# A change to a kernel

A Trainium2 kernel in raw Bass. Each change is traced through the code before it is run; then its result is given, and at the end why.

## The inputs

From the reference program:

~~~python
kernel_name = 'mk_gnn_resnorm_d4_gnn_r8_927f0b'
~~~

The reference program's inputs, by name, type and shape:

~~~text
x: float32 [12500, 64]
src: int32 [200000]
dst: int32 [200000]
edge_attr_64: float32 [200000, 64]
L0_gnn_W: float32 [64, 256]
L0_gnn_att_src: float32 [4, 64]
L0_gnn_att_dst: float32 [4, 64]
L0_gnn_bias: float32 [256]
L0_gnn_Wl: float32 [256, 64]
L0_gnn_bl: float32 [64]
L2_gnn_We_w: float32 [64, 64]
L2_gnn_We_b: float32 [64]
L2_gnn_eps: float32 [1, 1]
L2_gnn_W1: float32 [64, 128]
L2_gnn_b1: float32 [128]
L2_gnn_W2: float32 [128, 64]
L2_gnn_b2: float32 [64]
L3_gnn_Wl1: float32 [128, 64]
L3_gnn_bl1: float32 [128]
L3_gnn_Wr1: float32 [128, 64]
L3_gnn_Wl2: float32 [32, 128]
L3_gnn_bl2: float32 [32]
L3_gnn_Wr2: float32 [32, 128]
L3_gnn_Wl3: float32 [128, 32]
L3_gnn_bl3: float32 [128]
L3_gnn_Wr3: float32 [128, 32]
L3_gnn_Wl4: float32 [64, 128]
L3_gnn_bl4: float32 [64]
L3_gnn_Wr4: float32 [64, 128]
~~~

## The kernel

This version passes the check below. Parts that the changes do not touch are left out, as marked.

~~~python
import math
from contextlib import ExitStack
import concourse.bass as bass
from concourse import mybir
F32 = mybir.dt.float32
BF16 = mybir.dt.bfloat16
F16 = mybir.dt.float16
I16 = mybir.dt.int16
I32 = mybir.dt.int32
ALU = mybir.AluOpType
ACT = mybir.ActivationFunctionType
X_AXIS = mybir.AxisListType.X
P = 128
N_NODES = 12500
N_EDGES = 200000
D = 64
H = 4
HID = 128
LAT = 32
TILES = -(-N_NODES // P)
TAIL = N_NODES - (TILES - 1) * P
NPAD = TILES * P
C = 4
GE = P * C
SLOTS = 8
ROUNDS = -(-N_EDGES // (GE * SLOTS))
GROUPS = ROUNDS * SLOTS
FULL_GROUPS = N_EDGES // GE
EDGE_TAIL_P = (N_EDGES - FULL_GROUPS * GE) // C
TB = 7
BLOCKS = TILES // TB
HALF = TB * P // 2
NEG_SLOPE = 0.2
SCORE_RANGE = 16.0
FAR = -3e38
LN_EPS = 1e-5
GATW = H * D + H + 1
GAT_ROW = D + H
PAIRS = BLOCKS // 2
KT = 49
STEPS = KT // TB
CHUNK = 8
CHUNKS = KT * P // CHUNK
PER_TILE = P // CHUNK
WIDE_ROW = TILES * CHUNK
COLS = GROUPS * C
ROUND_COLS = SLOTS * C
TURN_SHARE = (1 << 16) // TB + 1
PIECES = [14, 14, 14, 7] * 2
PIECE_AT = [sum(PIECES[:j]) for j in range(len(PIECES))]
SRC_HALF = TILES // 2
UNIT = (TILES + 1) * LAT
assert STEPS * TB == KT and 2 * STEPS == BLOCKS and sum(PIECES) == TILES and WIDE_ROW % 2 == 0
assert PAIRS * 2 * TB == TILES and SLOTS % 4 == 0 and SLOTS & (SLOTS - 1) == 0 and (N_EDGES - FULL_GROUPS * GE) % C == 0
class Chain:
    def __init__(self, eng, sem):
        self.eng, self.sem, self.base, self.it, self.per, self.n = eng, sem, 0, 0, 0, 0
    def loop(self, it, per):
        if self.per == 0:
            self.base += self.n
        self.it, self.per, self.n = it, per, 0
    def __call__(self, ins):
        self.n += 1
        ins.then_inc(self.sem, 1)
        self.eng.wait_ge(self.sem, (self.base + self.n) if self.per == 0 else self.it * self.per + (self.base + self.n))
    def start(self, it, per):
        self.base, self.it, self.per, self.n = per, it, per, 0
    def close(self, trips):
        assert self.n == self.per, (self.n, self.per)
        self.base += trips * self.per
        self.it, self.per, self.n = 0, 0, 0
def build(nc, x, edge_attr, src_r, dst_r, dst_b, src_c, dst_c, w, out):
    ctx = ExitStack()
    with ctx:
        def sb(name, shape, dt=F32):
            return ctx.enter_context(nc.sbuf_tensor(name, shape, dt))
        def sem(name):
            return ctx.enter_context(nc.semaphore(name))
# ... lines 79 to 87 left out
        slots_free = {parts: sem(f"slots_free_{parts}") for parts in (1, 3)}
        gathered = {parts: [sem(f"gathered_{parts}_{s}") for s in range(SLOTS)] for parts in (1, 3)}
        for ps in passes:
            dt = F32 if ps["parts"] == 1 else BF16
            ps["table"] = nc.dram_tensor(f"table_{ps['name']}", (NPAD, ps["row"]), dt, kind="Internal").ap()
# ... lines 93 to 97 left out
            else:
                ps["nodes"] = nc.dram_tensor(f"nodes_{ps['name']}", (P, TILES * ps["row"]), BF16, kind="Internal").ap()
        counts = nc.dram_tensor("counts", (KT, P, TILES * P), BF16, kind="Internal").ap()
        ranges = nc.dram_tensor("ranges", (P, TB * 2), I32, kind="Internal").ap()
        STORING = ["gat", "gine", "sage1", "sage2", "sage3"]
# ... lines 103 to 105 left out
        step_sem = {key: sem(key) for key in step_users}
        def block_count(key, name, b):
            return b + (step_users[key].index(name) * BLOCKS + 1)
        tables_before, xp_before, stored = [], [], PAIRS
        for k, ps in enumerate(passes):
# ... lines 111 to 126 left out
        idx_loaded = [sem(f"idx_loaded_{s}") for s in range(SLOTS)]
# ... lines 128 to 150 left out
        X = sb("X", [P, TILES, D])
        ARENA = sb("ARENA", [P, 33602])
        taken = [0]
        def arena(cols, shape=None, dt=F32, at=None):
            if at is None:
                at, taken[0] = taken[0], taken[0] + cols
            assert at + cols <= 33602
            ap = ARENA[:, at:at + cols]
            return ap if dt is F32 else ap.bitcast(dt)
        ACC = arena(TILES * GATW)
        DEG = sb("DEG", [P, TILES])
        RDEG = sb("RDEG", [P, TILES])
        DST = sb("DST", [P, (GROUPS + 1) * C])
        NODE = sb("NODE", [P, TILES])
        TBASE = sb("TBASE", [P, TILES])
        COL = sb("COL", [P, P])
        BEHIND = sb("BEHIND", [P, 1])
        IDENT = sb("IDENT", [P, P])
        ZEROS = sb("ZEROS", [P, GATW], BF16)
        ZERO = ZEROS[:, 0:P]
        SPAN = sb("SPAN", [P, GROUPS + 1, 2], I32)
        SCHED = sb("SCHED", [P, BLOCKS + 2], I32)
        idx = sb("idx", [P, SLOTS, C], I32)
# ... lines 174 to 179 left out
        ONE = sb("ONE", [P, 1])
# ... lines 181 to 185 left out
        VALS = arena(TILES * 3 * H, dt=BF16).rearrange("p (t q k) -> p t q k", t=TILES, q=3)
        ASRC = arena(TILES * 2 * H).rearrange("p (t k) -> p t k", t=TILES)
        WSELF = arena(TILES * H).rearrange("p (t h) -> p t h", t=TILES)
        XP_AT, RING_AT, SLOTS_AT, INDEX_AT = 4 * UNIT, 4 * UNIT + 9408, 4 * UNIT + 9408 + 6272, 4 * UNIT + 9408 + 6272 + 4096
        XP_flat = arena(9408, dt=BF16, at=XP_AT)
        RING = arena(6272, dt=BF16, at=RING_AT).rearrange("p (b v) -> p b v", b=TILES)
        SRC16 = arena((COLS + ROUND_COLS) // 2, dt=I16, at=INDEX_AT)
        taken[0] = 0
        STAGE = arena(TILES * P, dt=BF16)
        MARKS = arena(8 * 512, dt=BF16)
# ... lines 196 to 198 left out
        KEY, AKEY = KEY_pad[:, 0:COLS], AKEY_pad[:, 0:COLS]
        BASES = arena(CHUNKS)
        RANGES = arena(P * TB * 2, dt=I32)
        dst_raw, src_raw, src_rows = arena(COLS, dt=I32), arena(COLS, dt=I32), arena(COLS, dt=I32)
        ends = arena(2 * COLS).rearrange("p (a j) -> p a j", a=2)
        FIRSTS, UPTO = arena(TB), arena(TB)
# ... lines 205 to 209 left out
        DSUM = sb("DSUM", [P, 2, 2 * D])
        MOST = sb("MOST", [P, 2])
        FLAG = sb("FLAG", [P, 1])
        HOTS = sb("HOTS", [P, 2])
        HOTS_I = sb("HOTS_I", [P, 2], I32)
        LASTS = sb("LASTS", [P, BLOCKS])
        TARGETS = sb("TARGETS", [P, STEPS + 1])
        INFO = sb("INFO", [P, 2], I32)
        GAINS = sb("GAINS", [P, STEPS], I32)
        rangev = sb("rangev", [P, 2 * H])
        WIDE = sb("WIDE", [P, 1], I32)
# ... lines 221 to 223 left out
        for k, ps in enumerate(passes):
# ... lines 225 to 244 left out
        def early(rows, cols):
            at = used[0]
            used[0] += cols
            return ACC[0:rows, at:at + cols]
        TOP = early(P, TILES * H).rearrange("p (t h) -> p t h", t=TILES)
# ... lines 250 to 252 left out
        W = early(D, H * D)
# ... lines 254 to 256 left out
        BD = early(P, 2 * P).rearrange("p (a k) -> p a k", a=2)
# ... lines 258 to 265 left out
        MST = sb("MST", [P, 2, D])
        CV = sb("CV", [P, D])
# ... lines 268 to 271 left out
        W2 = sb("W2", [P, D])
        b2 = sb("b2", [P, D])
        S1, S2 = sb("S1", [P, HID]), sb("S2", [HID, 2 * LAT])
        S3, S4 = sb("S3", [2 * LAT, HID]), sb("S4", [HID, 2 * D])
        sb1, sb2 = sb("sb1", [P, 1]), sb("sb2", [P, LAT])
        sb3, sb4 = sb("sb3", [P, 1]), sb("sb4", [P, D])
        hid = bigT[:, TB * P:2 * TB * P]
        def psum(name, cols):
            return ctx.enter_context(nc.psum_tensor(name, [P, cols], F32))
        ps_turn = psum("ps_turn", 2048)
        ps_hid = ps_turn[:, 0:1024]
        ps_dense = [ps_turn[:, 1024:1536], ps_turn[:, 1536:2048]]
        ps_out = psum("ps_out", 1024)
        ps_pair = psum("ps_pair", 1024)
        ps_agg = ps_pair[:, 0:512]
        ps_sums = [ps_out[:, 0:512], ps_agg[:, :], ps_out[:, 512:1024]]
        ps_exp_all = ps_pair[:, 512:1024]
        ps_gat = ps_exp_all[:, 64:64 + TB * D]
        ps_exp = ps_exp_all[:, 0:C * 2 * H].rearrange("p (c k) -> p c k", c=C)
        def units(lo, cols):
            return ARENA[:, lo * UNIT:lo * UNIT + (TILES + 1) * cols].rearrange("p (t k) -> p t k", k=cols)
        acc_of = [ACC[:, :].rearrange("p (t k) -> p t k", k=GATW)] + [
            units({"dev": 0, "gine": 0, "sage1": 0, "sage2": 3, "sage3": 1, "sage4": 0}[ps["name"]], ps["n"]) for ps in passes[1:]]
        Q2, Z, Q4 = units(2, LAT), units(0, LAT), units(2, D)
        const_loads = [
# ... lines 297 to 319 left out
        N_CONST = 16 * len(const_loads)
        block = ctx.enter_context(nc.Block())
        def upper_halves(ap):
            dims = ["a", "b", "c", "d"][:len(ap.shape) - 1]
            lead = " ".join(dims[:-1] + [""]) if len(dims) > 1 else ""
            last = dims[-1]
            axes = f"p {lead}"
            return ap.bitcast(BF16).rearrange(f"{axes}({last} two) -> {axes}{last} two", two=2)[(slice(None),) * len(ap.shape) + (1,)]
        def parts_of(n):
            return big[:, 0:n], big[:, TB * 2 * D:TB * 2 * D + n], tmp_flat[:, 2 * TB * D:2 * TB * D + n]
        def wide(eng):
            return eng.value_load(WIDE[0:1, 0:1], min_val=0, max_val=1)
        def settle(eng):
            eng.sem_inc(waits_passed, 1)
        def load_span(eng, regs, g):
            eng.reg_load(regs, SPAN[0:1, bass.ds(g, 1), :].rearrange("p a b -> p (a b)"))
        def load_spans(eng, spans, s, g):
            if s % 4 == 0:
                for q in range(2):
                    eng.reg_mov(spans[5][q], spans[3][q])
                eng.reg_load([reg for pair in spans[0:5] for reg in pair], SPAN[0:1, bass.ds(g, 5), :].rearrange("p a b -> p (a b)"))
        def this_span(eng, spans, s):
            return span(eng, spans[s % 4])
        def next_span(eng, spans, s):
            return span(eng, spans[s % 4 + 1])
        def last_span(eng, spans, s):
            return span(eng, spans[s % 4 - 1 if s % 4 else 5])
        def span(eng, regs):
            return (eng.snap(regs[0], min_val=0, max_val=TILES - 1), eng.snap(regs[1], min_val=1, max_val=TILES))
        def pieces_before(k, j):
            halves = len(PIECES) // 2
            return sum({"dev": 2 * KT if j < halves else 0}.get(p["name"], KT) for p in passes[1:k] if p["parts"] == 3)
        def units_before(k):
            return sum((4 if p["name"] == "dev" else 2) * KT for p in passes[1:k] if p["parts"] == 3)
        def pieces_of(k, half):
            both = range(len(PIECES))
            if passes[k]["name"] == "dev":
                return both[2 * half:2 * half + 2]
            return both[half * len(PIECES) // 2:(half + 1) * len(PIECES) // 2]
        def load_four(eng, spans, s, g):
            if s % 4 == 0:
                eng.reg_load([reg for pair in spans[0:4] for reg in pair], SPAN[0:1, bass.ds(g, 4), :].rearrange("p a b -> p (a b)"))
            return span(eng, spans[s % 4])
        def turn_registers(eng, name):
            return [eng.alloc_register(f"{name}_{q}") for q in ("turn_gain", "turn_share", "turn_base", "turn_first", "turn_upto")]
        def begin_turns(eng, turns):
            eng.reg_mov(turns[4], 0)
        def begin_step(eng, turns, b):
            gain, share, base, _, upto = turns
            eng.reg_load([gain], GAINS[0:1, bass.ds(b, 1)])
            eng.reg_mov(share, 0)
            eng.reg_mov(base, upto)
        def cold_rounds(eng, turns, r0, cold_round):
            gain, share, base, first, upto = turns
            eng.reg_mov(first, upto)
            eng.reg_add(share, share, gain)
            eng.reg_alu(upto, share, 16, ALU.arith_shift_right)
            eng.reg_add(upto, upto, base)
            first, upto = eng.snap(first, min_val=0, max_val=ROUNDS), eng.snap(upto, min_val=0, max_val=ROUNDS)
            with eng.If(first < upto):
                with eng.Fori(first, upto) as l:
                    cold_round(nc.s_assert_within(l + r0, 0, ROUNDS - 1, skip_runtime_bounds_check_because="upto <= ROUNDS - r0"))
# ... lines 382 to 397 left out
        def late_half(eng, b, late):
            with eng.If(b > 0):
                late(nc.s_assert_within(b - 1, 0, BLOCKS - 1, skip_runtime_bounds_check_because="b > 0"))
        @block.sync
        def _(sp):
            for dst, src in const_loads:
                sp.dma_start(dst, src).then_inc(loaded, 16)
            def feed(k):
                ps = passes[k]
                order = full_order[k]
                def load_dst(s, g):
                    sp.wait_ge(dstb_free, g + 1)
                    sp.dma_start(dstb[:, s % 2, :], dst_b[bass.ds(g, 1), :].rearrange("a e -> (a e)").partition_broadcast(P)).then_inc(dstb_loaded[s % 2], 16)
                def one(i, s, edges):
                    g = i * SLOTS + s
                    sp.wait_ge(ps["slots_free"], g + (order * GROUPS + 1))
                    sp.dma_start(idx[:, s, :], src_r[:, bass.ds(g * C, C)]).then_inc(idx_loaded[s], 16)
                    if ps["name"] == "gat":
                        load_dst(s + 1, g + 1)
                    if ps["name"] == "gine":
                        if not edges:
                            sp.sem_inc(edges_loaded[s], 16)
                        else:
                            sp.dma_start(ps["buf"][0:edges, s, :, D:2 * D],
                                         edge_attr[bass.ds(g * GE, edges * C), :].rearrange("(p c) d -> p c d", c=C)).then_inc(edges_loaded[s], 16)
                if ps["name"] == "gat":
                    load_dst(0, 0)
                if ps["name"] != "gine":
                    with sp.Fori(0, ROUNDS) as i:
                        for s in range(SLOTS):
                            one(i, s, P)
                else:
                    with sp.Fori(0, ROUNDS - 1) as i:
                        for s in range(SLOTS):
                            one(i, s, P)
                    for s in range(SLOTS):
                        g = (ROUNDS - 1) * SLOTS + s
                        one(ROUNDS - 1, s, P if g < FULL_GROUPS else EDGE_TAIL_P if g == FULL_GROUPS else 0)
            def build_sync(sp):
                sp.wait_ge(arena_open, 1)
                sp.dma_start(dst_raw, dst_c).then_inc(raw_loaded, 16)
                sp.dma_start(src_raw, src_c).then_inc(raw_loaded, 16)
                sp.dma_start(src_rows, src_r).then_inc(raw_loaded, 16)
                sp.wait_ge(ranges_in, 1)
                sp.dma_start(ranges, range_ends_i.rearrange("p m a -> p (m a)")).then_inc(ranges_stored, 16)
# ... lines 443 to 456 left out
            def load_piece(j, t, before):
                sp.wait_ge(piece_used[j], t + (before + 1))
                settle(sp)
                return lambda at: sp.dma_start(RING[:, PIECE_AT[j]:PIECE_AT[j] + PIECES[j], :],
                                               counts[bass.ds(t, 1), :, at * P:(at + PIECES[j]) * P].rearrange("a p (b v) -> p (a b) v", b=PIECES[j])
                                               ).then_inc(piece_loaded[j], 16)
# ... lines 463 to 480 left out
                def load_nodes(e, c):
                    sp.wait_ge(table_done, e * (16 * per) + 16 * (before + per))
                    settle(sp)
                    sp.dma_start(XP_flat[:, bass.ds(c * (TB * row), TB * row)], ps["nodes"][:, bass.ds(c * (TB * row), TB * row)]).then_inc(xp_loaded, 16)
# ... lines 485 to 501 left out
            with sp.If(wide(sp) > 0):
                with sp.Fori(0, GROUPS) as g:
                    sp.wait_ge(max_free, g + 1)
                    sp.dma_start(idx[:, 0, :], src_r[:, bass.ds(g * C, C)]).then_inc(max_loaded, 16)
                    sp.dma_start(dstb[:, 0, :], dst_b[bass.ds(g, 1), :].rearrange("a e -> (a e)").partition_broadcast(P)).then_inc(max_loaded, 16)
            feed(0)
# ... lines 508 to 514 left out
        def _(pool):
            pool.iota(COL[:, :], [[1, P]], base=0, channel_multiplier=0, allow_small_or_imprecise_dtypes=True).then_inc(consts_ready, 1)
            pool.iota(TBASE[:, :], [[P, TILES]], base=0, channel_multiplier=0, allow_small_or_imprecise_dtypes=True).then_inc(consts_ready, 1)
            pool.iota(NODE[:, :], [[P, TILES]], base=0, channel_multiplier=1, allow_small_or_imprecise_dtypes=True).then_inc(consts_ready, 1)
            pool.iota(BEHIND[:, :], [[1, 1]], base=TB, channel_multiplier=TB, allow_small_or_imprecise_dtypes=True).then_inc(consts_ready, 1)
            pool.memset(IDENT[:, :], 0.0).then_inc(consts_ready, 1)
            pool.wait_ge(consts_ready, 5)
            pool.affine_select(out=IDENT[:, :], in_=IDENT[:, :], compare_op=ALU.not_equal, fill=1.0, base=0,
                               pattern=[[-1, P]], channel_multiplier=1).then_inc(consts_ready, 1)
            pool.wait_ge(span_in, 1)
            pool.iota(big[:, 0:GROUPS], [[1, GROUPS]], base=0, channel_multiplier=0, allow_small_or_imprecise_dtypes=True).then_inc(group_numbers, 1)
            pool.partition_all_reduce(extreme[:, :, :].rearrange("p a g -> p (a g)"), extreme[:, :, :].rearrange("p a g -> p (a g)"),
                                      P, bass.bass_isa.ReduceOp.max).then_inc(span_red, 1)
# ... lines 528 to 531 left out
            with pool.If(wide(pool) > 0):
                with pool.Fori(0, GROUPS) as g:
                    pool.wait_ge(max_loaded, g * 32 + 32)
                    settle(pool)
                    for c in range(C):
                        pool.indirect_dma_start(passes[0]["buf"][:, 0, c, :], None, passes[0]["table"][:, :],
                                                bass.IndirectOffsetOnAxis(idx[:, 0, c:c + 1], 0)).then_inc(max_gathered, 16)
            def gather(ps, s):
                for c in range(C):
                    pool.indirect_dma_start(ps["buf"][:, s, c, 0:ps["row"]], None, ps["table"][:, :],
                                            bass.IndirectOffsetOnAxis(idx[:, s, c:c + 1], 0)).then_inc(ps["gathered"][s], 16)
            def gather_all(k):
                ps, order = passes[k], full_order[k]
                pool.wait_ge(table_done, 16 * tables_before[k])
                with pool.Fori(0, ROUNDS) as i:
                    for s in range(SLOTS):
                        pool.wait_ge(ps["slots_free"], i * SLOTS + (order * GROUPS + s + 1))
                        pool.wait_ge(idx_loaded[s], i * 16 + (order * ROUNDS * 16 + 16))
                        settle(pool)
                        gather(ps, s)
            def gather_cold(k):
                ps = passes[k]
                pool.wait_ge(table_done, 16 * tables_before[k])
                with pool.Fori(0, pool.value_load(INFO[0:1, 1:2], min_val=1, max_val=ROUNDS)) as i:
                    for s in range(SLOTS):
                        pool.reg_add(taken_slots, taken_slots, 1)
                        pool.wait_ge(ps["slots_free"], pool.snap(taken_slots, min_val=1, max_val=8 * GROUPS))
                        settle(pool)
                        gather(ps, s)
                pool.reg_add(taken_slots, taken_slots, SLOTS - 1)
            def build_pool():
                pool.wait_ge(arena_open, 1)
                pool.iota(spare[0], [[1, COLS]], base=0, channel_multiplier=0, allow_small_or_imprecise_dtypes=True).then_inc(build_numbers, 1)
                pool.iota(iota_f, [[1, WIDE_ROW]], base=0, channel_multiplier=0, allow_small_or_imprecise_dtypes=True).then_inc(build_numbers, 1)
                pool.iota(BASES, [[WIDE_ROW, CHUNKS]], base=0, channel_multiplier=0, allow_small_or_imprecise_dtypes=True).then_inc(build_numbers, 1)
                pool.iota(FIRSTS, [[CHUNK, TB]], base=0, channel_multiplier=CHUNK * TB, allow_small_or_imprecise_dtypes=True).then_inc(build_numbers, 1)
                pool.wait_ge(ends_in, 1)
                pool.partition_all_reduce(ends.rearrange("p a j -> p (a j)"), ends.rearrange("p a j -> p (a j)"),
                                          P, bass.bass_isa.ReduceOp.max).then_inc(ends_red, 1)
                pool.wait_ge(most_in, 1)
                pool.partition_all_reduce(MOST[:, :], MOST[:, :], P, bass.bass_isa.ReduceOp.max).then_inc(most_red, 1)
# ... lines 573 to 582 left out
        def node_tensor(pe, k, b):
            ps = passes[k]
            if ps["name"] in ("dev", "sage2", "sage4"):
                return
            pe.wait_ge(step_sem["stack_ready"], block_count("stack_ready", ps["name"], b))
            settle(pe)
            if ps["name"] == "gat":
                for j in range(2 * TB):
                    last = pe.transpose(ps_turn[:, j * P:(j + 1) * P], big[:, j * P:(j + 1) * P], IDENT[:, :])
                last.then_inc(step_sem["turned"], 1)
                return
            kdim = 2 * LAT if ps["name"] == "sage3" else 2 * D
            for j in range(TB):
                last = pe.transpose(ps_turn[0:kdim, j * P:(j + 1) * P], big[:, j * kdim:(j + 1) * kdim], IDENT[:, :])
            last.then_inc(step_sem["turned"], 1)
            wa = {"gine": W1S, "sage1": S1, "sage3": S3}[ps["name"]]
            wb = {"gine": W2, "sage1": S2, "sage3": S4}[ps["name"]]
            m = {"gine": D, "sage1": 2 * LAT, "sage3": 2 * D}[ps["name"]]
            pe.wait_ge(step_sem["copied"], block_count("copied", ps["name"], b))
            for q in range(2):
                last = pe.matmul(ps_hid[:, 512 * q:512 * q + HALF], wa[:, :], bigT[0:kdim, q * HALF:(q + 1) * HALF], start=True, stop=True)
            last.then_inc(step_sem["hidden"], 1)
            pe.wait_ge(step_sem["relued"], block_count("relued", ps["name"], b))
            for j in range(TB):
                last = pe.matmul(ps_out[:, j * m:(j + 1) * m], hid[:, j * P:(j + 1) * P], wb[:, :], start=True, stop=True)
            last.then_inc(step_sem["product"], 1)
        def gat_product(pe, b):
            pe.wait_ge(step_sem["copied"], block_count("copied", "gat", b))
            settle(pe)
            pe.wait_ge(product_read, b + 1)
            settle(pe)
            for j in range(TB):
                for q in range(2):
                    last = pe.matmul(ps_gat[:, j * D:(j + 1) * D], bigT[:, (2 * j + q) * P:(2 * j + q + 1) * P], MST[:, q, :],
                                     start=(q == 0), stop=(q == 1))
            last.then_inc(step_sem["product"], 1)
        @block.tensor
        def _(pe):
# ... lines 621 to 640 left out
            pe.wait_ge(prep_done, 3)
            pe.matmul(ps_agg[:, 0:P], biasb[:, 0, :], IDENT[:, :], start=True, stop=True).then_inc(prep_t, 1)
            with pe.Fori(0, PAIRS) as b:
                pe.wait_ge(score_in, b + 1)
                settle(pe)
                for q in range(2):
                    for j in range(TB):
                        last = pe.transpose(ps_turn[0:D, q * 1024 + j * P:q * 1024 + (j + 1) * P],
                                            big[:, (q * TB + j) * D:(q * TB + j + 1) * D], IDENT[:, :])
                    last.then_inc(score_t, 1)
                for q in range(2):
                    pe.wait_ge(score_c, b * 2 + (q + 1))
                    for j in range(q * TB, (q + 1) * TB):
                        last = pe.matmul(ps_out[:, j * 2 * H:(j + 1) * 2 * H], bigT[0:D, j * P:(j + 1) * P], Wa[:, :], start=True, stop=True)
                last.then_inc(score_mm, 1)
            def pass_tensor(k):
                ps = passes[k]
                gat = ps["name"] == "gat"
                n, parts, buf = ps["n"], ps["parts"], ps["buf"]
                hots = [onehot[0], onehot[1], onehot_rest] if parts == 1 else [onehot_h[0], onehot_h[1], onehot_rest_h]
                def aggregate(hot, s, done):
                    sums = ps_sums[hot]
                    if gat:
                        upper = upper_halves([*(onehots[:, q, :] for q in range(2)), onehot_rest_flat][hot])
                        for c in range(C):
                            for q in range(3):
                                pe.matmul(sums[:, H * D:H * D + (H if q else H + 1)], upper[:, c * P:(c + 1) * P],
                                          upper_halves(wparts[:, s % 2, c, q, 0:H if q else H + 1]),
# ... lines 669 to 679 left out
                def further_tile(prev):
                    pe.reg_add(rest, rest, 1)
                    count = pe.snap(rest, min_val=1, max_val=GROUPS * TILES)
                    pe.wait_ge(ps["rest_hot"], count)
                    settle(pe)
                    pe.wait_ge(ps["rest_acc"], count)
                    settle(pe)
                    aggregate(2, prev, ps["rest_agg"])
                def second_tile(prev, lo, hi):
                    with pe.If(lo + 1 < hi):
                        further_tile(prev)
                def further_tiles(prev, lo, hi):
                    with pe.If(lo + 2 < hi):
                        with pe.Fori(lo + 2, hi) as t:
                            further_tile(prev)
                def expand(g, lo, hi):
                    pe.wait_ge(logit_ready, g + 1)
                    pe.matmul(ps_exp_all[:, 0:C * 2 * H], ZERO[:, :], ZERO[:, 0:C * 2 * H], start=True, stop=False)
                    with pe.Fori(lo, hi) as t:
                        pe.reg_add(spread, spread, 1)
                        pe.wait_ge(nodehot_ready, pe.snap(spread, min_val=1, max_val=GROUPS * TILES))
                        for c in range(C):
                            for q in range(3):
                                last = pe.matmul(ps_exp[:, c, :], nodehot[:, c * P:(c + 1) * P],
                                                 VALS[:, bass.ds(t, 1), q, :].rearrange("p a k -> p (a k)"),
                                                 start=False, stop=False)
                        last.then_inc(expand_done, 1)
                    pe.matmul(ps_exp_all[:, 0:C * 2 * H], ZERO[:, :], ZERO[:, 0:C * 2 * H],
                              start=False, stop=True).then_inc(expand_open, 1)
                def one_round(i):
                    for s in range(SLOTS):
                        g = i * SLOTS + s
                        load_spans(pe, spans, s, g)
                        last = (s - 1) % SLOTS, *last_span(pe, spans, s)
                        second_tile(*last)
                        if gat:
                            expand(g + 1, *next_span(pe, spans, s))
                        further_tiles(*last)
                        if gat:
                            pe.wait_ge(messages_ready, g * 2 + 2)
                            settle(pe)
                            pe.wait_ge(ps["first_hot"], g + 2)
                        else:
                            pe.wait_ge(ps["gathered"][s], i * (16 * C) + (full_order[k] * ROUNDS + 1) * 16 * C)
                        settle(pe)
                        if ps["name"] == "gine":
                            pe.wait_ge(edges_loaded[s], i * 16 + 16)
                            settle(pe)
                        if not gat:
                            pe.wait_ge(ps["first_hot"], g + 1)
                            settle(pe)
                            pe.wait_ge(ps["first_acc"], g + 1)
# ... lines 732 to 734 left out
                    pe.reg_mov(reg, value)
                pe.wait_ge(pass_open, full_order[k] + 1)
                if gat:
                    pe.reg_mov(spread, 0)
                    pe.sem_inc(expand_done, 1)
                    load_span(pe, spans[0], 0)
                    expand(0, *span(pe, spans[0]))
                pe.matmul(ps_agg[:, 0:n], ZERO[:, :], ZEROS[:, 0:n], start=True, stop=True).then_inc(ps["first_agg"], 1)
                def dense(b, late=None):
                    if late:
                        late()
                    node_tensor(pe, k, b)
                def finish():
                    second_tile(SLOTS - 1, *span(pe, spans[3]))
                    further_tiles(SLOTS - 1, *span(pe, spans[3]))
                sweep(pe, one_round, finish, dense,
                      (lambda b: gat_product(pe, b)) if gat else None)
            def build_tensor():
                half, more = pe.alloc_register("pe_half"), pe.alloc_register("pe_more")
                bounds = [pe.alloc_register(f"pe_bound{q}") for q in range(8)]
                pe.reg_mov(half, 0)
                pe.reg_mov(more, 0)
                pe.wait_ge(ranges_loaded, 16)
                def count(c, marks, opens, closes):
                    for q in range(2):
                        at = (c % 2) * 1024 + q * 512
                        last = pe.matmul(ps_turn[:, at:at + WIDE_ROW // 2], marks[:, 0:P], marks[:, P + q * (WIDE_ROW // 2):P + (q + 1) * (WIDE_ROW // 2)],
                                         start=opens, stop=closes)
                    return last
                with pe.Fori(0, CHUNKS // 4) as i:
                    pe.reg_load(bounds, RANGES[0:1, bass.ds(i * 8, 8)])
                    for c in range(4):
# ... lines 767 to 783 left out
                        settle(pe)
                        count(c, MARKS[:, at + 1024:at + 2048], False, True).then_inc(chunk_done, 1)
            seen, turn, bank = pe.alloc_register("pe_pair"), pe.alloc_register("pe_turn"), pe.alloc_register("pe_bank")
            arrived = pe.alloc_register("pe_arrived")
            turns = turn_registers(pe, "pe")
            def dense_unit(k, t, u, srcs):
                ps = passes[k]
                n = 3 * ps["n"]
                XP = XP_flat[:, 0:srcs * n].rearrange("p (b w) -> p b w", b=srcs)
# ... lines 793 to 803 left out
            def pass_dense(k):
                ps = passes[k]
                n, buf, row = ps["n"], ps["buf"], ps["row"]
                dev = ps["name"] == "dev"
                def cold_round(r):
                    pe.reg_add(arrived, arrived, 16 * C)
                    for s in range(SLOTS):
                        lo, hi = load_four(pe, spans, s, r * SLOTS + s)
                        pe.wait_ge(ps["gathered"][s], pe.snap(arrived, min_val=1, max_val=len(passes) * ROUNDS * 16 * C))
                        settle(pe)
                        with pe.Fori(lo, hi) as t:
                            pe.reg_add(seen, seen, 1)
                            count = pe.snap(seen, min_val=1, max_val=len(passes) * GROUPS * TILES)
                            pe.wait_ge(pair_hot, count)
                            settle(pe)
                            pe.wait_ge(pair_acc, count)
                            settle(pe)
                            hot = onehot_ring[:, bass.ds(pe.snap(turn, min_val=0, max_val=1024), GE)]
                            sums = ps_pair[:, bass.ds(pe.snap(bank, min_val=0, max_val=512), n)]
                            for c in range(C):
                                for q in range(3):
                                    last = pe.matmul(sums, hot[:, c * P:(c + 1) * P], buf[:, s, c, q * n:(q + 1) * n],
                                                     start=(c == 0 and q == 0), stop=(c == C - 1 and q == 2))
                            last.then_inc(pair_agg, 1)
                            pe.reg_alu(turn, turn, 1024, ALU.bitwise_xor)
                            pe.reg_alu(bank, bank, 512, ALU.bitwise_xor)
# ... lines 830 to 875 left out
        def _(act):
# ... lines 877 to 897 left out
            def node_scalar(k, b, blk):
                ps = passes[k]
                name = ps["name"]
                if name in ("gine", "sage1", "sage3"):
                    kdim = 2 * LAT if name == "sage3" else 2 * D
                    bias = {"gine": b1, "sage1": sb1, "sage3": sb3}[name]
                    act.wait_ge(step_sem["turned"], block_count("turned", ps["name"], b))
                    act.activation(bigT[0:kdim, 0:TB * P], ps_turn[0:kdim, 0:TB * P], ACT.Copy).then_inc(step_sem["copied"], 1)
                    act.wait_ge(step_sem["hidden"], block_count("hidden", ps["name"], b))
                    act.activation(hid.rearrange("p (q n) -> p q n", q=2),
                                   ps_hid.rearrange("p (q n) -> p q n", q=2)[:, :, 0:HALF], ACT.Relu,
                                   bias=bias[:, :]).then_inc(step_sem["relued"], 1)
                if name == "dev":
                    act.wait_ge(dev_in, b + 1)
                    act.activation(tmp[:, 1, 0:TB * D], tmp[:, 1, 0:TB * D], ACT.Sqrt).then_inc(dev_out, 1)
                if name in ("gat", "dev", "gine", "sage4"):
                    act.wait_ge(step_sem["var_ready"], block_count("var_ready", ps["name"], b))
                    act.activation(small[:, 2, 0:TB], small[:, 1, 0:TB], ACT.Sqrt).then_inc(step_sem["std_ready"], 1)
                act.wait_ge(rows_ready[k + 1], b + 1)
                if name == "sage4":
# ... lines 918 to 947 left out
            def gat_copy(b, late):
                late()
                act.wait_ge(step_sem["turned"], block_count("turned", "gat", b))
                act.activation(bigT[:, :], ps_turn[:, 0:TB * H * D], ACT.Copy).then_inc(step_sem["copied"], 1)
            for k in range(len(passes)):
                if k == 0:
# ... lines 954 to 968 left out
        def same(dst, src):
            return nc.vector.tensor_scalar(dst, src, 1.0, None, ALU.mult)
        def node_vector(ve, step, k, split, b, blk):
            ps = passes[k]
            name, acc = ps["name"], acc_of[k]
            def blocked(ap):
                return ap[:, bass.ds(blk * TB, TB), :]
            def view(buf, cols):
                return buf.rearrange("p (t k) -> p t k", t=TB) if cols is None else buf[:, 0:TB * cols].rearrange("p (t k) -> p t k", t=TB)
            def bcast(ap, cols):
                return ap.unsqueeze(2).broadcast_to([P, TB, cols])
            def row(ap, cols=D):
                return ap.unsqueeze(1).broadcast_to([P, TB, cols])
            def layer_norm(b, y, dst):
# ... lines 983 to 990 left out
                ve.sem_inc(step_sem["var_ready"], 1)
                ve.wait_ge(step_sem["std_ready"], block_count("std_ready", ps["name"], b))
                step(ve.reciprocal(std, std))
                step(ve.tensor_tensor(dst, y, bcast(std, D), ALU.mult))
                return 8
            def store_parts(cols):
                v = parts_of(TB * cols)
                for q in range(2):
                    step(ve.tensor_tensor(v[q + 1], v[q], upper_halves(v[q]), ALU.subtract))
                ve.sem_inc(rows_ready[k + 1], 1)
# ... lines 1001 to 1006 left out
            if name == "gat":
                ve.wait_ge(step_sem["product"], block_count("product", ps["name"], b))
                step(ve.tensor_tensor(y, view(ps_gat, D), xb, ALU.add))
                ve.sem_inc(product_read, 1)
# ... lines 1011 to 1013 left out
                if not isinstance(b, int):
                    ve.wait_ge(step_sem["turned"], block_count("turned", "gat", b) + 1)
                    settle(ve)
                step(same(both[:, :, 0:D], xb))
# ... lines 1018 to 1038 left out
            if name == "gine":
# ... lines 1040 to 1045 left out
                ve.sem_inc(step_sem["stack_ready"], 1)
                ve.wait_ge(step_sem["product"], block_count("product", ps["name"], b))
                step(ve.tensor_tensor(y, view(ps_out, D), xb, ALU.add))
                step(ve.tensor_tensor(y, y, row(b2[:, :]), ALU.add))
# ... lines 1050 to 1052 left out
            if name == "sage1":
# ... lines 1054 to 1056 left out
                ve.sem_inc(step_sem["stack_ready"], 1)
                ve.wait_ge(step_sem["product"], block_count("product", ps["name"], b))
                prod = view(ps_out, 2 * LAT)
                pv = view(big, LAT)
# ... lines 1061 to 1102 left out
        def _(ve):
            step, late_step = Chain(ve, chain_sem), Chain(ve, late_chain_sem)
            LATE_STEPS = 14
# ... lines 1106 to 1254 left out
            def split(value, dst, part_axis):
                for q in range(3):
                    step(ve.tensor_copy(part_axis(dst, q), value))
                    if q < 2:
                        step(ve.tensor_tensor(value, value, part_axis(dst, q), ALU.subtract))
# ... lines 1260 to 1272 left out
                def hot(q, cols, t):
                    return ve.scalar_tensor_tensor(oh[q], DST[:, bass.ds(cols, C)].unsqueeze(2).broadcast_to([P, C, P]),
                                                   TBASE[:, bass.ds(t, 1)], COL[:, :].unsqueeze(1).broadcast_to([P, C, P]),
                                                   ALU.subtract, ALU.is_equal)
                def add(t, q):
                    a = acc[:, bass.ds(t, 1), :]
                    return ve.tensor_tensor(a, a, ps_sums[q][:, 0:n].unsqueeze(1), ALU.add)
                def rest_begin(g, lo, hi):
                    with ve.If(lo + 1 < hi):
                        hot(2, g * C, nc.s_assert_within(lo + 1, 1, TILES - 1, skip_runtime_bounds_check_because="lo + 1 < hi")).then_inc(ps["rest_hot"], 1)
# ... lines 1283 to 1298 left out
                        ve.sem_inc(ps["slots_free"], 1)
                def spread_dst(i, s, lo, hi):
                    ve.wait_ge(dstb_loaded[s % 2], i * (SLOTS // 2 * 16) + (16 * (s // 2) + 16))
                    settle(ve)
                    with ve.Fori(lo, hi) as t:
                        ve.wait_ge(expand_done, ve.snap(spread, min_val=1, max_val=GROUPS * TILES + 1))
                        ve.tensor_scalar(nodehot[:, :], dstb[:, s % 2, :], NODE[:, bass.ds(t, 1)], None, ALU.is_equal).then_inc(nodehot_ready, 1)
                        ve.reg_add(spread, spread, 1)
# ... lines 1307 to 1340 left out
                def finish():
                    rest_begin(GROUPS, *span(ve, spans[3]))
                    sum_last(0, GROUPS, *span(ve, spans[3]), frees=False)
                    ve.wait_ge(ps["first_acc"], GROUPS + 2)
                    settle(ve)
# ... lines 1346 to 1370 left out
                def dense(b, late_half=None):
                    step.loop(b, per)
                    if gat:
                        gat_normalise(ve, step, b)
                        late_half()
                    else:
                        node_vector(ve, step, k, split, b, b)
                def late(b):
                    late_step.start(b, LATE_STEPS)
                    node_vector(ve, late_step, k, split, b, b)
                    assert late_step.n == late_step.per
# ... lines 1382 to 1438 left out
                def mark(marks, q, j, ready):
                    ve.tensor_scalar(marks[:, P:P + WIDE_ROW], IOTA16, BASES[:, bass.ds(q, 1)], KEY_pad[:, bass.ds(j, 1)],
                                     ALU.add, ALU.is_equal).then_inc(ready, 1)
                    ve.tensor_scalar(marks[:, 0:P], COL16, AKEY_pad[:, bass.ds(j, 1)], None, ALU.is_equal).then_inc(ready, 1)
# ... lines 1443 to 1504 left out
                def take_indices(s, g):
                    ve.tensor_copy(idx[:, s, :], SRC16[:, bass.ds(g * C, C)]).then_inc(ps["slots_free"], 1)
                def hot(cols, t):
                    ring = onehot_ring[:, bass.ds(ve.snap(turn, min_val=0, max_val=1024), GE)].rearrange("p (c v) -> p c v", c=C)
                    return ve.scalar_tensor_tensor(ring, DST[:, bass.ds(cols, C)].unsqueeze(2).broadcast_to([P, C, P]),
                                                   TBASE[:, bass.ds(t, 1)], COL[:, :].unsqueeze(1).broadcast_to([P, C, P]),
                                                   ALU.subtract, ALU.is_equal)
                def add():
                    a = acc[:, bass.ds(ve.snap(prev, min_val=0, max_val=TILES), 1), :]
                    return ve.tensor_tensor(a, a, ps_pair[:, bass.ds(ve.snap(bank, min_val=0, max_val=512), n)].unsqueeze(1), ALU.add)
# ... lines 1515 to 1531 left out
                def flush():
                    ve.reg_add(after, pairs, 1)
                    count = ve.snap(after, min_val=1, max_val=len(passes) * GROUPS * TILES)
                    ve.wait_ge(pair_agg, count)
                    settle(ve)
                    ve.wait_ge(pair_acc, count)
                    settle(ve)
                    step(add())
                    settle(ve)
                    ve.reg_mov(prev, TILES)
                def take_dense(t, u, half):
                    done = u * 2 + (units_before(k) + half + 1)
                    j = pieces_of(k, half)[-1]
                    ve.wait_ge(piece_used[j], u + (pieces_before(k, j) + 2))
                    settle(ve)
                    ve.tensor_reduce(DSUM[:, half, 0:n], ps_dense[half][:, 0:3 * n].rearrange("p (q v) -> p v q", q=3), X_AXIS, ALU.add).then_inc(dense_read, 1)
                    ve.wait_ge(dense_read, done + 2)
                    settle(ve)
                    a = acc[:, bass.ds(t, 1), :]
                    ve.scalar_tensor_tensor(a, DSUM[:, half, 0:n].unsqueeze(1), FLAG[:, 0:1], a, ALU.mult, ALU.add).then_inc(dense_added, 1)
                    ve.wait_ge(dense_added, done)
                    settle(ve)
                def unit(t, u, rounds):
                    take_dense(t, u, 0)
                    if rounds:
                        cold_rounds(ve, turns, r0, cold_round)
                    take_dense(t, u, 1)
# ... lines 1559 to 1596 left out
WEIGHTS = ["L0_gnn_W", "L0_gnn_att_src", "L0_gnn_att_dst", "L0_gnn_bias", "L0_gnn_Wl", "L0_gnn_bl",
# ... lines 1598 to 1600 left out
def kernel(**inputs):
# ... lines 1602 to 1619 left out
    aps = {name: nc.dram_tensor(name, a.shape, mybir.dt.from_np(a.dtype), kind="ExternalInput").ap()
           for name, a in arrays.items()}
    out = nc.dram_tensor("out", (NPAD, D), F32, kind="ExternalOutput").ap()
# ... lines 1623 to 1626 left out
~~~

## The check

Each version is built for the chip and then run in the instruction-level simulator with its race detector on. The run must end, and the outputs must be finite and agree with the reference within bounds. A version can fail by a data race, a semaphore race, a deadlock, NaN or inf, wrong values, a read of memory that it has not written, or a refusal by the build. The simulator fills memory that was never written with NaN and refuses most reads of bytes that still belong to an earlier tile. The race detector takes semaphore waits and drains, with what follows from them, as order. Queue order serves between TensorE's matmuls and transposes, except in the row-tile case below; on another engine it does not order a compute instruction's write after an earlier compute instruction's read, whatever the distance. It also counts as data races, when nothing orders them, two engines on one PSUM bank and 32-partition quadrant, reads included; two matmuls from different row tiles of one tiling mode into one bank and quadrant; and two Pool instructions in which different Q7 cores both read or both write the same 16 partitions, the cores being counted from each operand's start partition. A wait on an engine's compute instruction covers its earlier compute instructions. Most reads of SBUF or PSUM bytes last written under another tensor's name are refused, padding included.

## Change 1, to the kernel above

~~~diff
--- before.py
+++ after.py
@@ -46,6 +46,7 @@
 COLS = GROUPS * C
 ROUND_COLS = SLOTS * C
 TURN_SHARE = (1 << 16) // TB + 1
+AHEAD = 5
 PIECES = [14, 14, 14, 7] * 2
 PIECE_AT = [sum(PIECES[:j]) for j in range(len(PIECES))]
 SRC_HALF = TILES // 2
@@ -281,6 +282,7 @@
         ps_turn = psum("ps_turn", 2048)
         ps_hid = ps_turn[:, 0:1024]
         ps_dense = [ps_turn[:, 1024:1536], ps_turn[:, 1536:2048]]
+        ps_fill = [ps_turn[:, 2048 - P:2048], ps_turn[:, 0:2 * P]]
         ps_out = psum("ps_out", 1024)
         ps_pair = psum("ps_pair", 1024)
         ps_agg = ps_pair[:, 0:512]
@@ -408,12 +410,12 @@
                 def load_dst(s, g):
                     sp.wait_ge(dstb_free, g + 1)
                     sp.dma_start(dstb[:, s % 2, :], dst_b[bass.ds(g, 1), :].rearrange("a e -> (a e)").partition_broadcast(P)).then_inc(dstb_loaded[s % 2], 16)
+                def load_idx(s, g):
+                    sp.wait_ge(ps["slots_free"], g + (order * GROUPS + 1))
+                    sp.dma_start(idx[:, s % SLOTS, :], src_r[:, bass.ds(g * C, C)]).then_inc(idx_loaded[s % SLOTS], 16)
                 def one(i, s, edges):
                     g = i * SLOTS + s
-                    sp.wait_ge(ps["slots_free"], g + (order * GROUPS + 1))
-                    sp.dma_start(idx[:, s, :], src_r[:, bass.ds(g * C, C)]).then_inc(idx_loaded[s], 16)
-                    if ps["name"] == "gat":
-                        load_dst(s + 1, g + 1)
+                    load_idx(s, g)
                     if ps["name"] == "gine":
                         if not edges:
                             sp.sem_inc(edges_loaded[s], 16)
@@ -422,10 +424,16 @@
                                          edge_attr[bass.ds(g * GE, edges * C), :].rearrange("(p c) d -> p c d", c=C)).then_inc(edges_loaded[s], 16)
                 if ps["name"] == "gat":
                     load_dst(0, 0)
-                if ps["name"] != "gine":
-                    with sp.Fori(0, ROUNDS) as i:
+                    for s in range(AHEAD):
+                        load_idx(s, s)
+                    with sp.Fori(0, ROUNDS - 1) as i:
                         for s in range(SLOTS):
-                            one(i, s, P)
+                            load_idx(s + AHEAD, i * SLOTS + (s + AHEAD))
+                            load_dst(s + 1, i * SLOTS + (s + 1))
+                    for s in range(SLOTS):
+                        if s + AHEAD < SLOTS:
+                            load_idx(s + AHEAD, (ROUNDS - 1) * SLOTS + s + AHEAD)
+                        load_dst(s + 1, (ROUNDS - 1) * SLOTS + s + 1)
                 else:
                     with sp.Fori(0, ROUNDS - 1) as i:
                         for s in range(SLOTS):
@@ -653,6 +661,9 @@
                     for j in range(q * TB, (q + 1) * TB):
                         last = pe.matmul(ps_out[:, j * 2 * H:(j + 1) * 2 * H], bigT[0:D, j * P:(j + 1) * P], Wa[:, :], start=True, stop=True)
                 last.then_inc(score_mm, 1)
+            def fill(n, wide):
+                for _ in range(n):
+                    pe.matmul(ps_fill[wide], ZERO[:, :], ZEROS[:, 0:P << wide], start=True, stop=True)
             def pass_tensor(k):
                 ps = passes[k]
                 gat = ps["name"] == "gat"
@@ -693,10 +704,12 @@
                         with pe.Fori(lo + 2, hi) as t:
                             further_tile(prev)
                 def expand(g, lo, hi):
+                    fill(5, 0)
                     pe.wait_ge(logit_ready, g + 1)
                     pe.matmul(ps_exp_all[:, 0:C * 2 * H], ZERO[:, :], ZERO[:, 0:C * 2 * H], start=True, stop=False)
                     with pe.Fori(lo, hi) as t:
                         pe.reg_add(spread, spread, 1)
+                        fill(5, 0)
                         pe.wait_ge(nodehot_ready, pe.snap(spread, min_val=1, max_val=GROUPS * TILES))
                         for c in range(C):
                             for q in range(3):
@@ -716,6 +729,7 @@
                             expand(g + 1, *next_span(pe, spans, s))
                         further_tiles(*last)
                         if gat:
+                            fill(6, 0)
                             pe.wait_ge(messages_ready, g * 2 + 2)
                             settle(pe)
                             pe.wait_ge(ps["first_hot"], g + 2)
@@ -744,6 +758,9 @@
                     if late:
                         late()
                     node_tensor(pe, k, b)
+                    if gat:
+                        pe.wait_ge(step_sem["copied"], block_count("copied", "gat", b))
+                        settle(pe)
                 def finish():
                     second_tile(SLOTS - 1, *span(pe, spans[3]))
                     further_tiles(SLOTS - 1, *span(pe, spans[3]))
@@ -814,6 +831,7 @@
                         with pe.Fori(lo, hi) as t:
                             pe.reg_add(seen, seen, 1)
                             count = pe.snap(seen, min_val=1, max_val=len(passes) * GROUPS * TILES)
+                            fill(3, 1)
                             pe.wait_ge(pair_hot, count)
                             settle(pe)
                             pe.wait_ge(pair_acc, count)
~~~

### Trace

1. Hunks in order.
- Hunk 1 adds `AHEAD = 5`.
- Hunk 2 adds `ps_fill`: `ps_turn` columns 1920..2047, and columns 0..255.
- Hunk 3 splits out `load_idx`, with slot `s % SLOTS`; touches `idx`, `idx_loaded`, `slots_free`; takes `load_dst` out of `one`.
- Hunk 4 gives gat its own SP loop: `load_idx` five groups ahead, `load_dst` one ahead. Every other name now takes the `else` branch.
- Hunk 5 adds `fill`: `ZERO` times `ZEROS` into `ps_fill[wide]`, `start=True`.
- Hunks 6 and 7 call `fill(5, 0)` twice in `expand` and `fill(6, 0)` in `one_round`, gat only.
- Hunk 8 adds a PE wait on `copied` after `node_tensor` for gat.
- Hunk 9 calls `fill(3, 1)` in `cold_round` of `pass_dense`.

2. Constants. TILES = 98, GE = 512, ROUNDS = ceil(200000/4096) = 49, GROUPS = 392, BLOCKS = 14, GATW = 261, HALF = 448. A bank holds 512 fp32 columns, so `ps_turn` spans four banks, numbered 0 to 3 relative to its start. `ps_fill[0]` is in bank 3; `ps_fill[1]` is in bank 0.

3. Operands of `fill`. `ZERO` is `ZEROS[:, 0:P]`, bf16, 128 by 128. `ZEROS[:, 0:128]` and `ZEROS[:, 0:256]` fit in 261 columns. Outputs of 128 and 256 fp32 columns each lie within one bank. The writer of `ZEROS` is left out. The printed `expand` reads `ZERO` as its first matmul, and `pe.matmul(ps_agg[:, 0:n], ZERO[:, :], ZEROS[:, 0:n]...` reads n columns, so the tensor is filled for this pass. The first `fill` comes after `pe.wait_ge(pass_open, ...)`, though before `logit_ready`. Legal operands.

4. Index range of `load_idx`. Prologue: g = 0..4 into slots 0..4. Loop i = 0: g = 5..12 into slots 5,6,7,0,..,4, equal to g mod 8. At i = 47: g = 381..388. Tail: s = 0,1,2 give g = 389, 390, 391. Every group is loaded once, 49 per slot, so `idx_loaded[s]` gains 16 per round as the pool's `i * 16 + (order * ROUNDS * 16 + 16)` expects. The largest source column is 391*4+3 = 1567, inside COLS = 1568.

5. `load_dst` range. Before: g = 0, then 1..392. After: 0, loop 1..384, tail 385..392. Buffer parity `s % 2` equals g mod 2 since SLOTS is even. Totals on `dstb_loaded` are unchanged.

6. Can an `idx` slot be overwritten early? `load_idx(s, g)` keeps `sp.wait_ge(ps["slots_free"], g + (order * GROUPS + 1))` for its own g, the same condition per group as before. Two loads on one `idx_loaded[s]` are eight groups apart, and that wait for g separates them as it did. No new race on `idx`.

7. Can the new SP order deadlock? `load_dst(g+1)` now stands behind a wait `slots_free >= g+6` (order 0). The starting credit is left out; the eight slots allow at most 8. With 8, the wait needs g−2 frees, that is groups up to g−3 released. What depends on `load_dst(g+1)`? `spread_dst` for g+1, then `expand(g + 1, ...)` on PE, which precedes the aggregation of group g. Release of group g−3 needs only `dstb` up to g−2 or g−1, loaded in earlier trips. For g = 0: waits for 1..6 are met by the credit. For g = 100: the wait for 106 needs 98 frees, groups 0..97, while `load_dst(100)` is already issued. If the release lags by one more group (a dummy first release in `sum_last`), the need is still at most group g−2, whose PE work uses `expand` up to g only. The placement of the release in the vector round is left out; the printed lines show no cycle.

8. The `else` branch for non-gat names. For gine it is the old code. Any other name fed through `feed` would run rounds 0..47 in the loop and round 48 unrolled, with `edges` ignored outside gine: the same loads.

9. `fill(.., 0)` against bank 3 in the gat pass. Gat transposes write `ps_turn[:, j * P:(j + 1) * P]` for j up to 13, columns 0..1791, so columns 1536..1791 share bank 3. `gat_copy` reads `ps_turn[:, 0:TB * H * D]`, 1792 columns. The Trainium skill, "PSUM — Partial Sum Buffer", states that two engines on one bank and quadrant collide even at disjoint columns. So is a fill ordered after ACT's copy? Hunk 8 puts `pe.wait_ge(step_sem["copied"], block_count("copied", "gat", b))` straight after the transposes of block b; `copied` is incremented on that `act.activation` itself, and the count is the one `gat_product` waits for. PE issues no fill between the transposes and that wait. ACT's next copy waits on `turned` of block b+1, incremented on the last transpose; a wait on an engine's compute instruction covers its earlier compute instructions, fills included. Both directions close.

10. Can hunk 8 deadlock? `gat_copy` runs `late()` and then waits `turned` for b. ACT's late half concerns block b−1 and depends on `product`, which PE issues in its own `late()` before `node_tensor`. The vector late half waits `turned` count b+1, already incremented before the new wait. None of these needs PE past the new wait.

11. Earlier readers of bank 3. The score loop writes `q * 1024 + j * P`, up to column 1919, and PE waits `score_c` at `b * 2 + (q + 1)` for both q before leaving, which follows the copy out. Closed, if `score_c` is the copy's increment; that line is left out. `build_tensor` uses all four banks; its position against the gat pass is left out, and `STAGE` sits over `ACC` in the arena, which the gat pass holds.

12. Data and written-bits for `fill(.., 0)`. Columns 1920..2047 carry no gat data. `start=True` clears bits of bank 3 only; the open group of `expand` is in `ps_pair[:, 512:1024]`, and `ps_sums` are in `ps_out` and `ps_pair`. No open group is disturbed. Fills against other matmuls: full 128 rows, PE queue order serves.

13. `fill(3, 1)` against bank 0 in dense passes. `ps_dense` is columns 1024..2047, banks 2 and 3, so a dense group left open across cold rounds keeps its bits and data. Bank 0 carries transposes and `ps_hid`. In `node_tensor` PE waits `copied` before the hidden matmuls and `relued` before the product matmuls; those cover both ACT reads of `ps_turn`. A later fill therefore follows them, and ACT's next read waits `turned`. For dev, sage2 and sage4 `node_tensor` returns at once. The last reader from `build_tensor`'s chunks (even chunks use bank 0) against the first cold fill is left out of the print.

14. Weighing. No printed line leads to a failure. Open points lie in omitted code: the release timing of step 7 and the build's last read of bank 0 in step 13. The riskiest new access is `fill(.., 0)` writing bank 3 beside ACT's `gat_copy` read, closed by the added `pe.wait_ge(step_sem["copied"], block_count("copied", "gat", b))`. The forecast is a pass, with a PSUM bank race or a deadlock as the residual risks.

Verdict before the run: it passes the check (chance of passing: 70 in 100).

### Result

The version passed the check.

## Why change 1 passed

A near version failed with a data race:

~~~text
PsumBankConflict: PSUM bank conflict (core 0): PE WRITE(ps_turn) and the earlier Activation READ(ps_turn) both use PSUM bank 3, partitions 0-31, and nothing orders them: the earlier instruction is Activation instruction #690 and engine PE is only synchronized with Activation instructions through #689.
Prior Instruction I-9069 : ACT Activation wait:S[turned]>=R[Activation_tmp_8854] out=[dt.float32@bigT_set:[[1792, 128], [1, 1792]]] in=[dt.float32@ps_turn_set:[[2048, 128], [1, 1792]], 0, 1, 0] func=ActivationFunctionType.Copy  update:S[copied]++1
[cut]
~~~

From that version to this one:

~~~diff
--- before.py
+++ after.py
@@ -759,4 +759,7 @@
                         late()
                     node_tensor(pe, k, b)
+                    if gat:
+                        pe.wait_ge(step_sem["copied"], block_count("copied", "gat", b))
+                        settle(pe)
                 def finish():
                     second_tile(SLOTS - 1, *span(pe, spans[3]))
~~~

The most exposed place is `ps_fill[0] = ps_turn[:, 2048 - P:2048]`, columns 1920..2047. With 512 fp32 columns per bank, these share one bank with columns 1536..1791, the tail of what `gat_copy` reads in `ps_turn[:, 0:TB * H * D]` (7·4·64 = 1792 columns). The deciding rule comes from the Trainium skill, "PSUM — Partial Sum Buffer": two engines on one bank and quadrant collide even at disjoint columns, and the checker counts such a pair as a race unless a wait orders it.

The line that holds is `pe.wait_ge(step_sem["copied"], block_count("copied", "gat", b))` after `node_tensor`. `copied` is incremented on the ScalarE copy itself, so no later fill can overlap that read. In the other direction, the next copy waits on `turned`, incremented on the last transpose, behind every earlier fill.

The near version lacks exactly that wait. Its message names I-9069, the 1792-column `Copy` with `wait:S[turned]` and `update:S[copied]++1`, on bank 3, with PE synchronized only through #689 while the copy is #690. The PE write is cut from the message; by elimination it is a `fill(.., 0)` matmul, since the kernel passed without this wait before the change and `fill(.., 0)` is the only write that the change adds to bank 3. Before the change the only printed gat-pass writes to that bank were the transposes; `gat_product` waits on `copied`, and it is handed to the left-out `sweep`, while `dense` runs `late()` ahead of the transposes. Chip behaviour: not run.

The trace in hindsight. Step 9 decided it: it placed columns 1920..2047 in bank 3 with the tail of the 1792-column copy and closed both directions with `copied` and `turned`, the two semaphores that the near version's message shows on the copy. Step 7 rested on a guessed starting credit of 8 for `slots_free` and on a left-out release. Steps 3, 10, 11 and 13 rested partly on left-out lines: the writer of `ZEROS`, ScalarE's late half, the increment of `score_c`, and the build's last read of bank 0. The simulator pass settles the two open doubts of step 14 for that run: the reordered SP loads did not deadlock, and `fill(3, 1)` met no unordered reader of bank 0.

To carry over. When filler matmuls are added into unused columns of a PSUM tensor, work out their bank from the column offset, list every ScalarE or VectorE access to that bank, and find a wait that orders each one against the fills in both directions; disjoint columns give no protection.
